# Hand-synchronised cross-attention plus 4-bit FFN kernel: five engine programs with hardware loops, hi/lo float32r matmuls and aliased buffers

A Trainium2 kernel in raw Bass, reviewed for correctness before it was run.

## The reference

~~~python
import numpy as np
import jax
import jax.numpy as jnp
def _softmax(x, axis=-1):
    return jax.nn.softmax(x, axis=axis)
def _gelu(x):
    return jax.nn.gelu(x, approximate=True)
def _silu(x):
    return jax.nn.silu(x)
def _sigmoid(x):
    return jax.nn.sigmoid(x)
def _layernorm(x, axis=-1, eps=1e-05):
    m = jnp.mean(x, axis=axis, keepdims=True)
    v = jnp.var(x, axis=axis, keepdims=True)
    return (x - m) / jnp.sqrt(v + eps)
def _scatter_add(tgt, idx, src, axis=0):
    return tgt.at[idx].add(src)
def _segment_sum(src, seg, n):
    return jax.ops.segment_sum(src, seg, n)
kernel_name = 'mk_xattn_ffn_d1_seqx_r4_da8483'
def setup_inputs(seed: int=0):
    np.random.seed(seed)
    _w = jnp.asarray
    def _rec_inputs():
        import jax
        import jax.numpy as jnp
        _rk = jax.random.key(seed)
        x = -7.109e-05 + 0.9999 * jax.random.normal(jax.random.fold_in(_rk, 1), (8, 256, 1024), jnp.float32)
        _lenS = 256 - jax.random.randint(jax.random.fold_in(_rk, 7), (8,), 0, max(1, 256 // 4) + 1, jnp.int32)
        _lenS2 = 256 - jax.random.randint(jax.random.fold_in(_rk, 8), (8,), 0, max(1, 256 // 4) + 1, jnp.int32)
        _ctx_4096P = jax.random.normal(jax.random.fold_in(_rk, 11), (8, 16, 1024), jnp.float32)
        _ctx_4096c = jax.random.dirichlet(jax.random.fold_in(_rk, 511), 0.3 * jnp.ones((16,), jnp.float32), (8, 256))
        _ctx_4096t = jnp.einsum('bsk,bkd->bsd', _ctx_4096c, _ctx_4096P)
        _ctx_4096t = _ctx_4096t * jax.lax.rsqrt(jnp.mean(jnp.square(_ctx_4096t)) + 1e-12) * 0.953939
        ctx_4096 = -2.6191e-05 + 0.999952 * (_ctx_4096t + 0.3 * jax.random.normal(jax.random.fold_in(_rk, 611), (8, 256, 1024), jnp.float32))
        return (x, ctx_4096)
    x, ctx_4096 = _rec_inputs()
    def _L0_xattn_setup():
        import jax, jax.numpy as jnp
        import numpy as np
        TEXT_DIM = 1024
        FEATURE_DIM = 1024
        def _xavier_uniform(key, shape):
            fan_in, fan_out = (shape[1], shape[0])
            limit = float(np.sqrt(6.0 / (fan_in + fan_out)))
            return jax.random.uniform(key, shape, jnp.float32, -limit, limit)
        key = jax.random.key(seed)
        k1, k2, k3, k4 = jax.random.split(key, 4)
        text = jax.random.normal(k1, (8, 512, TEXT_DIM), jnp.float32)
        features = jax.random.normal(k2, (8, 144, FEATURE_DIM), jnp.float32)
        Wq = _xavier_uniform(k3, (FEATURE_DIM, TEXT_DIM))
        bq = jnp.zeros((FEATURE_DIM,), jnp.float32)
        Wk = _xavier_uniform(k4, (FEATURE_DIM, FEATURE_DIM))
        bk = jnp.zeros((FEATURE_DIM,), jnp.float32)
        return {'text': text, 'features': features, 'Wq': Wq, 'bq': bq, 'Wk': Wk, 'bk': bk}
    _L0_xattn_all = _L0_xattn_setup()
    _L0_xattn_in = {k: v for k, v in _L0_xattn_all.items() if k in ('Wq', 'bq', 'Wk', 'bk')}
    del _L0_xattn_all
    def _L0_ffn_setup():
        import jax, jax.numpy as jnp
        import numpy as np
        BITS = 4
        GROUPSIZE = 128
        INF = 1024
        OUTF = 1024
        MAXQ = (1 << BITS) - 1
        key = jax.random.key(seed)
        k0, k1, k2, k3, k4 = jax.random.split(key, 5)
        x = jax.random.normal(k0, (4, 512, INF), dtype=jnp.float32)
        qweight = jax.random.randint(k1, (INF // 32 * BITS, OUTF), 0, 2147483647, dtype=jnp.int32)
        qzeros = jax.random.randint(k2, (INF // GROUPSIZE, OUTF // 32 * BITS), 0, 2147483647, dtype=jnp.int32)
        scales = jax.random.uniform(k3, (INF // GROUPSIZE, OUTF), dtype=jnp.float32, minval=0.005, maxval=0.02)
        bias = jax.random.normal(k4, (OUTF,), dtype=jnp.float32) * 0.01
        g_idx = (jnp.arange(INF) // GROUPSIZE).astype(jnp.int32)
        return {'x': x, 'qweight': qweight, 'qzeros': qzeros, 'scales': scales, 'bias': bias, 'g_idx': g_idx}
    _L0_ffn_all = _L0_ffn_setup()
    _L0_ffn_in = {k: v for k, v in _L0_ffn_all.items() if k in ('qweight', 'qzeros', 'scales', 'bias', 'g_idx')}
    del _L0_ffn_all
    return {'x': x, 'ctx_4096': ctx_4096, 'L0_xattn_Wq': _L0_xattn_in['Wq'], 'L0_xattn_bq': _L0_xattn_in['bq'], 'L0_xattn_Wk': _L0_xattn_in['Wk'], 'L0_xattn_bk': _L0_xattn_in['bk'], 'L0_ffn_qweight': _L0_ffn_in['qweight'], 'L0_ffn_qzeros': _L0_ffn_in['qzeros'], 'L0_ffn_scales': _L0_ffn_in['scales'], 'L0_ffn_bias': _L0_ffn_in['bias'], 'L0_ffn_g_idx': _L0_ffn_in['g_idx']}
def reference(x, ctx_4096, L0_xattn_Wq, L0_xattn_bq, L0_xattn_Wk, L0_xattn_bk, L0_ffn_qweight, L0_ffn_qzeros, L0_ffn_scales, L0_ffn_bias, L0_ffn_g_idx):
    import jax
    import jax.numpy as jnp
    def _L0_xattn_ref(text, features, Wq, bq, Wk, bk):
        import jax, jax.numpy as jnp
        import numpy as np
        TEXT_DIM = 1024
        FEATURE_DIM = 1024
        def _xavier_uniform(key, shape):
            fan_in, fan_out = (shape[1], shape[0])
            limit = float(np.sqrt(6.0 / (fan_in + fan_out)))
            return jax.random.uniform(key, shape, jnp.float32, -limit, limit)
        Q = jnp.einsum('btx,dx->btd', text, Wq) + bq
        K = jnp.einsum('bpx,dx->bpd', features, Wk) + bk
        scale = 1.0 / jnp.sqrt(jnp.asarray(K.shape[-1], K.dtype))
        scores = jnp.einsum('btd,bpd->btp', Q, K) * scale
        attn = jax.nn.softmax(scores, axis=-1)
        attended = jnp.einsum('btp,bpd->btd', attn, features)
        return attended
    def _L0_ffn_ref(x, qweight, qzeros, scales, bias, g_idx):
        import jax, jax.numpy as jnp
        import numpy as np
        BITS = 4
        GROUPSIZE = 128
        INF = 1024
        OUTF = 1024
        MAXQ = (1 << BITS) - 1
        shifts = jnp.arange(0, 32, BITS, dtype=jnp.int32)
        zeros = (qzeros[:, :, None] >> shifts[None, None, :] & MAXQ) + 1
        zeros = zeros.reshape(scales.shape).astype(scales.dtype)
        w = qweight[:, None, :] >> shifts[None, :, None] & MAXQ
        w = w.reshape(-1, qweight.shape[1])
        wbin = jnp.where(w > 0, jnp.asarray(1.0, scales.dtype), jnp.asarray(-1.0, scales.dtype))
        weights = scales[g_idx] * (wbin - zeros[g_idx])
        out = x.reshape(-1, x.shape[-1]) @ weights
        out = out.reshape(x.shape[:-1] + (weights.shape[1],)) + bias
        return out
    x = x + _L0_xattn_ref(_layernorm(x, axis=-1), ctx_4096, L0_xattn_Wq, L0_xattn_bq, L0_xattn_Wk, L0_xattn_bk)
    x = x + _L0_ffn_ref(_layernorm(x, axis=-1), L0_ffn_qweight, L0_ffn_qzeros, L0_ffn_scales, L0_ffn_bias, L0_ffn_g_idx)
    return x
_drawn_inputs = setup_inputs
def setup_inputs(seed=0):
    import zlib
    import numpy as np
    out = dict(_drawn_inputs(seed))
    spreads = {'L0_xattn_bq': (0.0, 0.441), 'L0_xattn_bk': (0.0, 0.8)}
    factors = {'L0_ffn_bias': 8.0}
    for name, (base, spread) in spreads.items():
        noise = np.random.default_rng([zlib.crc32(name.encode()), seed]).standard_normal(out[name].shape)
        drawn = base * np.exp(spread * noise) if base else spread * noise
        out[name] = jnp.asarray(drawn.astype(out[name].dtype))
    for name, factor in factors.items():
        out[name] = (out[name] * factor).astype(out[name].dtype)
    return out
~~~

## The kernel

A first version; none has passed the check yet.

The kernel computes layer norm, cross-attention and a dequantised FFN for 8 batches of 256 rows in one launch. It folds the two projections into one matrix `Wq^T Wk`, held as a high and a low float32r part, so each product is three fast matmuls with nearly fp32 accuracy. While that matrix is built, VectorE unpacks the 4-bit weights, fetching scales and zero points with a one-hot matmul. Each engine runs its own loops, software-pipelined over batches and then over 128-row tiles, with counted semaphores and initial credits.

~~~python
from contextlib import ExitStack
import concourse.bass as bass
from concourse import mybir
ALU = mybir.AluOpType
ACT = mybir.ActivationFunctionType
AX_X = mybir.AxisListType.X
F32 = mybir.dt.float32
F32R = mybir.dt.float32r
BF16 = mybir.dt.bfloat16
I32 = mybir.dt.int32
P = 128
HALF = 512
EPS = 1e-5
NIB = 4
MASK = (1 << NIB) - 1
QUADRANTS = (0, 32, 64)
def wait(eng, sem, value):
    if not (isinstance(value, int) and value <= 0):
        eng.wait_ge(sem, value)
class Order:
    def __init__(self, eng, sem):
        self.eng, self.sem, self.base, self.k = eng, sem, 0, 0
    def link(self, ins):
        ins.then_inc(self.sem, 1)
        self.k += 1
        self.eng.wait_ge(self.sem, self.base + self.k)
    def link_apart(self, ins, passed):
        self.link(ins)
        self.eng.sem_inc(passed, 1)
    def enter(self, turn, per_turn):
        self.start, self.per_turn = self.base + self.k, per_turn
        self.base, self.k = self.start + turn * per_turn, 0
    def leave(self, turns):
        assert self.k == self.per_turn, (self.k, self.per_turn)
        self.base, self.k = self.start + turns * self.per_turn, 0
def xattn_ffn_kernel(nc, x, ctx, Wq, bq, Wk, bk, qweight, qzeros, scales, bias, g_idx, out):
    B, S, D = x.shape
    G = scales.shape[0]
    assert ctx.shape == x.shape and S == 2 * P and D == 2 * HALF and bq.shape[0] == D
    NB = D // P
    QT = S // P
    PACK = 32 // NIB
    assert NB == PACK == 8 and qweight.shape[0] == P
    SCALE = 1.0 / float(D) ** 0.5
    TILES = B * QT
    x_rows = x.rearrange("b (t p) d -> b p t d", p=P)
    ctx_rows = ctx.rearrange("b (t p) d -> b p t d", p=P)
    out_tiles = out.rearrange("b (t p) d -> (b t) p d", p=P)
    wq_rows = Wq.rearrange("(p c) i -> p c i", c=NB)
    wk_rows = Wk.rearrange("(p c) j -> p c j", c=NB)
    x1_dram = nc.dram_tensor("x1_scratch", [B * QT, P, D], F32).ap()
    x1_batches = x1_dram.rearrange("(b t) p d -> b p t d", t=QT)
    with ExitStack() as stack:
        def sb(name, shape, dt):
            return stack.enter_context(nc.sbuf_tensor(name, shape, dt))
        def sem(name):
            return stack.enter_context(nc.semaphore(name))
        proj_hi = sb("proj_hi", [P, NB, D], F32R)
        proj_lo = sb("proj_lo", [P, NB, D], F32R)
        shared = sb("shared", [P, 16 * D], F32R)
        def part(n, *dims):
            v = shared[:, n * 2 * D:(n + 1) * 2 * D]
            return v.rearrange("p (a n) -> p a n", a=dims[0])
        wk_hi = shared[:, 0:NB * D].rearrange("p (c j) -> p c j", c=NB)
        wk_lo = shared[:, NB * D:2 * NB * D].rearrange("p (c j) -> p c j", c=NB)
        xT_hi, xT_lo = part(0, NB), part(1, NB)
        tT_hi, tT_lo = part(2, NB), part(3, NB)
        cT_hi, cT_lo = part(4, NB), part(5, NB)
        cn_hi, cn_lo = part(6, QT), part(7, QT)
        yT_hi = [shared[:, (2 * i) * D:(2 * i + 1) * D] for i in range(2)]
        yT_lo = [shared[:, (2 * i + 1) * D:(2 * i + 2) * D] for i in range(2)]
        wf = sb("wf", [P, NB, D], F32)
        xin = sb("xin", [P, QT, D], F32)
        cin = sb("cin", [P, QT, D], F32)
        xres = sb("xres", [P, QT, D], F32)
        prob = sb("prob", [P, QT, S], F32)
        wq_pt = sb("wq_pt", [P, 2 * D], F32R)
        wq_hi = wq_pt[:, 0:D].rearrange("p (c i) -> p c i", c=NB)
        wq_lo = wq_pt[:, D:2 * D].rearrange("p (c i) -> p c i", c=NB)
        pT_hi = wq_pt[:, 0:QT * S].rearrange("p (k q) -> p k q", k=QT)
        pT_lo = wq_pt[:, D:D + QT * S].rearrange("p (k q) -> p k q", k=QT)
        wrow = sb("wrow", [P, D], F32)
        packed = wrow[:, :].bitcast(I32)
        nibble = prob[:, :, :].rearrange("p a b -> p (a b)").bitcast(I32)
        KT = QUADRANTS[-1] + G
        gid = sb("gid", [KT, D], BF16)
        s3_all = sb("s3", [P, D], BF16)
        s3 = s3_all[0:KT, :]
        zz = sb("zz", [KT, D], BF16)
        onehot = sb("onehot", [KT, P], BF16)
        ident = sb("ident", [P, P], F32)
        pid = sb("pid", [KT, 1], F32)
        pidi = sb("pidi", [KT, 1], I32)
        bcols = sb("bcols", [P, 2, NB], F32)
        bhl = sb("bhl", [P, 2, NB, 2], F32R)
        ucol = sb("ucol", [P, NB], F32)
        wcol = sb("wcol", [P, NB], F32)
        bb = sb("bb", [P, NB], F32)
        bsum = sb("bsum", [P, 2], F32)
        stats = sb("stats", [P, QT, 2, 6], F32)
        mv = sb("mv", [P, QT, 2], F32)
        rstd = sb("rstd", [P, QT], F32)
        power = sb("power", [P, QT], F32)
        cnew = sb("cnew", [P, QT], F32)
        ccur = sb("ccur", [P, QT], F32)
        rmax = sb("rmax", [P, QT], F32)
        nmax = sb("nmax", [P, QT], F32)
        ebias = sb("ebias", [P, QT], F32)
        esum = sb("esum", [P, QT], F32)
        rsum = sb("rsum", [P, QT], F32)
        ones2 = sb("ones2", [P, 2], F32)
        bank = [stack.enter_context(nc.psum_tensor(f"bank{i}", [P, HALF], F32)) for i in range(8)]
        s_small = sem("small_loaded")
        s_tab = [sem(f"table_loaded{i}") for i in range(3)]
        s_const = sem("constants_made")
        s_wkl = [sem(f"wk_loaded{i}") for i in range(4)]
        s_wkhi, s_wklo = sem("wk_hi"), sem("wk_lo")
        s_wql = [sem(f"wq_loaded{i}") for i in range(2)]
        s_wqhi, s_wqlo, s_wqused = sem("wq_hi"), sem("wq_lo"), sem("wq_used")
        s_m, s_mhi, s_mlo = sem("proj_summed"), sem("proj_hi_done"), sem("proj_lo_done")
        s_wcol = sem("wcol_done")
        s_bhl, s_tbl, s_oh = sem("bias_parts"), sem("tables_made"), sem("onehot_made")
        s_g, s_w = sem("gathered"), sem("weights_half_made")
        s_u, s_wr, s_wrow, s_cons = sem("u_summed"), sem("wrow_summed"), sem("wrow_copied"), sem("u_beta_done")
        s_xl, s_stat, s_rstd, s_xn = sem("x_loaded"), sem("ln_stats"), sem("ln_rstd"), sem("xn_done")
        s_xtr, s_xhi, s_xlo = sem("xn_transposed"), sem("xT_hi_done"), sem("xT_lo_done")
        s_cl, s_ctr, s_chi, s_clo = sem("ctx_loaded"), sem("ctx_transposed"), sem("cT_hi_done"), sem("cT_lo_done")
        s_t, s_thi, s_tlo = sem("t_step"), sem("tT_hi_done"), sem("tT_lo_done")
        s_sc, s_eb, s_e = sem("scored"), sem("exp_bias"), sem("exp_done")
        s_ptr, s_phi, s_plo = sem("prob_transposed"), sem("pT_hi_done"), sem("pT_lo_done")
        s_cnhi, s_cnlo = sem("cn_hi_done"), sem("cn_lo_done")
        s_pv, s_x1, s_xrl, s_x1st = sem("pv_summed"), sem("x1_done"), sem("xres_loaded"), sem("x1_stored")
        s_dot = sem("row_terms")
        s_whi, s_wlo, s_wlo2 = sem("w_hi_done"), sem("w_lo_first_half"), sem("w_lo_second_half")
        s_yl = [sem(f"x1_loaded{i}") for i in range(4)]
        s_bias = sem("bias_loaded")
        s_ystat, s_yrstd, s_yn, s_yb = sem("y_stats"), sem("y_rstd"), sem("yn_done"), sem("x1_plus_bias")
        s_ytr, s_yhi, s_ylo = sem("yn_transposed"), sem("yT_hi_done"), sem("yT_lo_done")
        s_ff, s_o = sem("ffn_summed"), sem("out_done")
        s_st = [sem(f"out_stored{i}") for i in range(4)]
        s_dve, s_act, s_pool = sem("vector_order"), sem("scalar_order"), sem("gpsimd_order")
        s_pass = sem("wait_passed")
        wk_stage = [cin[:, 0, :], cin[:, 1, :], xin[:, 0, :], xin[:, 1, :]]
        wq_stage = [xres[:, i, :].rearrange("p (c i) -> p c i", c=NB) for i in range(2)]
        y_slot = [xin[:, 0, :], xin[:, 1, :], cin[:, 0, :], cin[:, 1, :]]
        yn_slot = [wrow[:, :], xres[:, 0, :]]
        bias_rows = xres[:, 1, :]
        gid_i = wf[0:KT, 7, :].bitcast(I32)
        gid_f = wf[0:KT, 6, :]
        sc_f = wf[0:KT, 5, :]
        qz = wf[0:G, 3, 0:P].bitcast(I32)
        qz_n = wf[0:G, 2, :].bitcast(I32)
        LOOP_M = NB // 2 - 1
        UNROLL = 4
        LOOP_F = TILES // UNROLL - 1
        MCRED = 4
        WCRED = 2
        block = stack.enter_context(nc.Block())
        NU = NB // 2
        x_unit_after = {2: 0, 4: 1, 6: 2}
        c_unit_after = {3: 0, 4: 1, 5: 2, 6: 3}
        def blocks(u):
            return slice(2 * u, 2 * u + 2)
        def flat(v):
            return v.rearrange("p a n -> p (a n)")
        @block.sync
        def _(sp):
            for r, row in enumerate((bq, bk)):
                sp.dma_start(bcols[:, r, :], row.rearrange("(p c) -> p c", c=NB)).then_inc(s_small, 16)
            def load_wq(b, slot):
                sp.dma_start(wq_stage[slot], wq_rows[:, :, bass.ds(b * P, P)]).then_inc(s_wql[slot], 16)
            load_wq(0, 0)
            for c in range(NB):
                if c >= 4:
                    sp.wait_ge(s_wklo, c - 3)
                sp.dma_start(wk_stage[c % 4], wk_rows[:, c, :]).then_inc(s_wkl[c % 4], 16)
                if c == 3:
                    load_wq(1, 1)
                    sp.wait_ge(s_const, 5)
                    for q in QUADRANTS:
                        sp.dma_start(gid_i[q:q + G, :], g_idx.rearrange("(o n) -> o n", o=1).broadcast_to([G, D])
                                     ).then_inc(s_tab[0], 16)
                        sp.dma_start(sc_f[q:q + G, :], scales).then_inc(s_tab[1], 16)
                    sp.dma_start(qz, qzeros).then_inc(s_tab[2], 16)
                    sp.dma_start(packed, qweight).then_inc(s_tab[2], 16)
            sp.wait_ge(s_wklo, NB)
            sp.dma_start(xin[:, :, :], x_rows[0]).then_inc(s_xl, 16)
            sp.dma_start(cin[:, :, :], ctx_rows[0]).then_inc(s_cl, 16)
            def wq_turn(b, slot):
                sp.wait_ge(s_wqlo, 2 * b + 2)
                load_wq(b + 2, slot)
            with sp.Fori(0, LOOP_M) as k:
                wq_turn(2 * k, 0)
                wq_turn(2 * k + 1, 1)
            def load_x(b):
                wait(sp, s_xtr, NU * b)
                wait(sp, s_dot, b)
                sp.dma_start(xin[:, :, :], x_rows[b]).then_inc(s_xl, 16)
            def batch(b, ahead=2):
                if not (isinstance(b, int) and b == 0):
                    wait(sp, s_x1st, 16 * (b - 1))
                    sp.dma_start(xres[:, :, :], x_rows[b - 1]).then_inc(s_xrl, 16)
                if ahead == 2:
                    load_x(b + 2)
                if ahead == 0:
                    sp.wait_ge(s_xtr, NU * B)
                    sp.wait_ge(s_dot, B)
                    for t in range(2):
                        sp.dma_start(y_slot[t], x1_dram[t]).then_inc(s_yl[t], 16)
                if not (isinstance(b, int) and b == 0):
                    sp.wait_ge(s_x1, 4 * b)
                    sp.dma_start(x1_batches[b - 1], xres[:, :, :]).then_inc(s_x1st, 16)
                if ahead >= 1:
                    sp.wait_ge(s_cnlo, 4 * b + 4)
                    sp.wait_ge(s_ctr, NU * b + NU)
                    sp.dma_start(cin[:, :, :], ctx_rows[b + 1]).then_inc(s_cl, 16)
            load_x(1)
            sp.wait_ge(s_wqlo, 2 * NB)
            batch(0)
            with sp.Fori(1, B - 2) as b:
                batch(b)
            batch(B - 2, ahead=1)
            batch(B - 1, ahead=0)
            sp.wait_ge(s_cnlo, 4 * B)
            sp.wait_ge(s_ctr, NU * B)
            sp.dma_start(y_slot[2], x1_dram[2]).then_inc(s_yl[2], 16)
            sp.wait_ge(s_x1st, 16 * (B - 1))
            sp.dma_start(xres[:, :, :], x_rows[B - 1]).then_inc(s_xrl, 16)
            sp.wait_ge(s_x1, 4 * B)
            sp.dma_start(x1_batches[B - 1], xres[:, :, :]).then_inc(s_x1st, 16)
            sp.wait_ge(s_x1st, 16 * B)
            sp.dma_start(bias_rows, bias.rearrange("(o n) -> o n", o=1).broadcast_to([P, D])).then_inc(s_bias, 16)
            def tile(k, j, ahead):
                if ahead:
                    s = (j + 3) % UNROLL
                    wait(sp, s_st[s], 16 * k if j == 0 else 16 * (k + 1))
                    sp.dma_start(y_slot[s], x1_dram[UNROLL * k + j + 3]).then_inc(s_yl[s], 16)
                sp.wait_ge(s_o, 2 * (UNROLL * k + j) + 2 + MCRED)
                sp.dma_start(out_tiles[UNROLL * k + j], y_slot[j]).then_inc(s_st[j], 16)
            with sp.Fori(0, LOOP_F) as k:
                for j in range(UNROLL):
                    tile(k, j, True)
            for j in range(UNROLL):
                tile(LOOP_F, j, j == 0)
            for j in range(UNROLL):
                sp.wait_ge(s_st[j], 16 * (LOOP_F + 1))
        @block.gpsimd
        def _(pool):
            order = Order(pool, s_pool)
            order.link(pool.memset(ident[:, :], 0.0))
            pool.affine_select(out=ident[:, :], in_=ident[:, :], compare_op=ALU.not_equal, fill=1.0,
                               base=0, pattern=[[-1, P]], channel_multiplier=1).then_inc(s_const, 1)
            pool.memset(power[:, :], -0.5).then_inc(s_const, 1)
            pool.memset(ones2[:, :], 1.0).then_inc(s_const, 1)
            pool.memset(gid_i, 0).then_inc(s_const, 1)
            pool.memset(sc_f, 0.0).then_inc(s_const, 1)
            pool.memset(zz[:, :], 0.0).then_inc(s_const, 1)
            order.link(pool.memset(pidi[:, :], 0))
            for q in QUADRANTS:
                order.link(pool.iota(pidi[q:q + G, :], [[0, 1]], base=0, channel_multiplier=1))
            pool.sem_inc(s_const, 1)
            def rsqrt(n, stat, var, done, made):
                pool.wait_ge(stat, n)
                pool.tensor_tensor(made, var, power[:, 0:made.shape[1]], ALU.pow).then_inc(done, 1)
            pool.wait_ge(s_tab[1], 16 * len(QUADRANTS))
            order.link(pool.tensor_tensor(sc_f, sc_f, sc_f, ALU.add))
            order.link(pool.tensor_copy(s3, sc_f))
            for lo, hi in ((32, 64), (64, KT), (64, KT)):
                order.link(pool.tensor_tensor(sc_f[lo:hi, :], sc_f[lo:hi, :], s3[lo:hi, :], ALU.subtract))
                order.link(pool.tensor_copy(s3[lo:hi, :], sc_f[lo:hi, :]))
            pool.sem_inc(s_tbl, 1)
            pool.wait_ge(s_const, 6)
            rsqrt(1, s_stat, mv[:, :, 1], s_rstd, rstd[:, :])
            rsqrt(2, s_stat, mv[:, :, 1], s_rstd, rstd[:, :])
            def batch(b, ahead=2):
                for h in range(2 * QT):
                    kt, cols = h // 2, slice(h % 2 * HALF, (h % 2 + 1) * HALF)
                    pool.wait_ge(s_cnhi, QT * b + kt + 1)
                    pool.tensor_tensor(cn_lo[:, kt, cols], cin[:, kt, cols], cn_hi[:, kt, cols].bitcast(F32),
                                       ALU.subtract).then_inc(s_cnlo, 1)
                    if h == 1 and ahead == 2:
                        rsqrt(b + 3, s_stat, mv[:, :, 1], s_rstd, rstd[:, :])
            batch(0)
            with pool.Fori(1, B - 2) as b:
                batch(b)
            batch(B - 2, ahead=1)
            def tile_rsqrt(t):
                rsqrt(t + 1, s_ystat, mv[:, 0, 1:2], s_yrstd, rstd[:, 0:1])
            tile_rsqrt(0)
            batch(B - 1, ahead=0)
            for t in range(NB // 2, NB):
                pool.wait_ge(s_whi, t + 1)
                pool.tensor_tensor(proj_lo[:, t, :], wf[:, t, :], proj_hi[:, t, :].bitcast(F32),
                                   ALU.subtract).then_inc(s_wlo2, 1)
            def add_bias(t, j):
                pool.wait_ge(s_yn, t + 1)
                pool.tensor_tensor(y_slot[j], y_slot[j], bias_rows, ALU.add).then_inc(s_yb, 1)
            tile_rsqrt(1)
            pool.wait_ge(s_bias, 16)
            def tile(k, j, ahead=True):
                add_bias(UNROLL * k + j, j)
                if ahead:
                    tile_rsqrt(UNROLL * k + j + 2)
            with pool.Fori(0, LOOP_F) as k:
                for j in range(UNROLL):
                    tile(k, j)
            for j in range(UNROLL):
                tile(LOOP_F, j, j < 2)
        @block.scalar
        def _(act):
            def copy(out_, in_):
                return act.activation(out_, in_, ACT.Copy)
            act.wait_ge(s_small, 32)
            copy(bhl[:, :, :, 0], bcols[:, :, :]).then_inc(s_bhl, 1)
            def wq_split(b, slot, n_loaded, h, first=False):
                cs = slice(4 * h, 4 * h + 4)
                if h == 0:
                    act.wait_ge(s_wql[slot], n_loaded)
                if not first:
                    act.wait_ge(s_wqused, 2 * b - 1 + h)
                copy(wq_hi[:, cs, :], wq_stage[slot][:, cs, :]).then_inc(s_wqhi, 1)
            wq_split(0, 0, 16, 0, first=True)
            wq_split(0, 0, 16, 1, first=True)
            for c in range(NB):
                act.wait_ge(s_wkl[c % 4], 16 * (c // 4 + 1))
                copy(wk_hi[:, c, :], wk_stage[c % 4]).then_inc(s_wkhi, 1)
            def proj(k, par, last=False):
                b = 2 * k + par
                for h in range(2):
                    if not last:
                        wq_split(b + 1, 1 - par, 16 * (k + 1 + par), h)
                for h in range(2):
                    act.wait_ge(s_m, 2 * b + h + 1)
                    copy(proj_hi[:, b, h * HALF:(h + 1) * HALF], bank[2 * par + h][:, :]).then_inc(s_mhi, 1)
            with act.Fori(0, LOOP_M) as k:
                proj(k, 0)
                proj(k, 1)
            proj(LOOP_M, 0)
            proj(LOOP_M, 1, last=True)
            def x_hi(b, u):
                act.wait_ge(s_xtr, NU * b + u + 1)
                wait(act, s_t, NB * (b - 1) + 2 * u + 2)
                copy(flat(xT_hi[:, blocks(u), :]), bank[5][:, :]).then_inc(s_xhi, 1)
            def c_hi(b, u):
                act.wait_ge(s_ctr, NU * b + u + 1)
                wait(act, s_sc, b)
                copy(flat(cT_hi[:, blocks(u), :]), bank[6][:, :]).then_inc(s_chi, 1)
            act.wait_ge(s_wr, 1)
            copy(wrow[:, 0:HALF], bank[0][:, :]).then_inc(s_wrow, 1)
            copy(wrow[:, HALF:D], bank[1][:, :]).then_inc(s_wrow, 1)
            for u in range(NU):
                x_hi(0, u)
            def p_hi(b):
                act.wait_ge(s_ptr, b + 1)
                wait(act, s_pv, 4 * b)
                copy(pT_hi.rearrange("p k q -> p (k q)"), bank[4][:, :]).then_inc(s_phi, 1)
            def exps(b):
                act.wait_ge(s_eb, b + 1)
                wait(act, s_ptr, b)
                wait(act, s_x1, 4 * b)
                for q in range(QT):
                    act.activation(prob[:, q, :], bank[4][:, q * S:(q + 1) * S], ACT.Exp, bias=ebias[:, q:q + 1],
                                   scale=SCALE, accum_out=esum[:, q:q + 1]).then_inc(s_e, 1)
            def batch(b, ahead=2):
                first = isinstance(b, int) and b == 0
                for i in range(NB):
                    if i == 1 and not first:
                        p_hi(b - 1)
                    if ahead and i in x_unit_after:
                        x_hi(b + 1, x_unit_after[i])
                    if i in c_unit_after:
                        c_hi(b, c_unit_after[i])
                act.wait_ge(s_t, NB * b + NB)
                if first:
                    act.wait_ge(s_cons, 2)
                for j in range(NB):
                    act.activation(tT_hi[:, j, :], bank[j // 2][:, j % 2 * S:(j % 2 + 1) * S], ACT.Identity,
                                   bias=ucol[:, j:j + 1]).then_inc(s_thi, 1)
                if ahead:
                    x_hi(b + 1, NU - 1)
                wait(act, s_pv, 4 * b)
                act.wait_ge(s_cl, 16 * (b + 1))
                for kt in range(QT):
                    copy(cn_hi[:, kt, :], cin[:, kt, :]).then_inc(s_cnhi, 1)
                exps(b)
            batch(0)
            with act.Fori(1, B - 2) as b:
                batch(b)
            batch(B - 2, ahead=1)
            batch(B - 1, ahead=0)
            for t in range(NB):
                copy(proj_hi[:, t, :], wf[:, t, :]).then_inc(s_whi, 1)
                if t == 1:
                    p_hi(B - 1)
            def y_hi(t, par):
                for h in range(2):
                    act.wait_ge(s_ytr, 2 * t + h + 1)
                    wait(act, s_ff, 2 * (t - 1))
                    copy(yT_hi[par][:, h * HALF:(h + 1) * HALF], bank[4 + 2 * par + h][:, :]).then_inc(s_yhi, 1)
            act.wait_ge(s_pv, 4 * B)
            y_hi(0, 0)
            with act.Fori(0, LOOP_F) as k:
                for j in range(UNROLL):
                    y_hi(UNROLL * k + j + 1, (j + 1) % 2)
            for j in range(UNROLL - 1):
                y_hi(UNROLL * LOOP_F + j + 1, (j + 1) % 2)
        @block.vector
        def _(dve):
            order = Order(dve, s_dve)
            dve.sem_inc(s_mlo, MCRED)
            dve.sem_inc(s_o, MCRED)
            dve.sem_inc(s_wcol, WCRED)
            def low(out_, full, hi, done):
                return dve.tensor_tensor(out_, full, hi.bitcast(F32), ALU.subtract).then_inc(done, 1)
            def wq_split(b, slot, h):
                cs = slice(4 * h, 4 * h + 4)
                dve.wait_ge(s_wqhi, 2 * b + h + 1)
                low(wq_lo[:, cs, :], wq_stage[slot][:, cs, :], wq_hi[:, cs, :], s_wqlo)
            def wk_split(c):
                dve.wait_ge(s_wkhi, c + 1)
                low(wk_lo[:, c, :], wk_stage[c % 4], wk_hi[:, c, :], s_wklo)
            dve.wait_ge(s_bhl, 1)
            low(bhl[:, :, :, 1], bcols[:, :, :], bhl[:, :, :, 0], s_bhl)
            wq_split(0, 0, 0)
            wq_split(0, 0, 1)
            for c in range(NB):
                wk_split(c)
            order.link(dve.tensor_tensor(bb[:, :], bcols[:, 0, :], bcols[:, 1, :], ALU.mult))
            dve.tensor_reduce(bsum[:, 0:1], bb[:, :], AX_X, ALU.add).then_inc(s_cons, 1)
            dve.wait_ge(s_const, 7)
            order.link(dve.tensor_copy(pid[:, :], pidi[:, :]))
            dve.wait_ge(s_tab[0], 16 * len(QUADRANTS))
            order.link(dve.tensor_scalar(gid_f, gid_i, 0.0, float(G), ALU.is_lt, ALU.mult))
            order.link(dve.tensor_tensor(gid_f, gid_f, gid_i, ALU.add))
            order.link(dve.tensor_scalar(gid[:, :], gid_f, 0.0, float(G - 1), ALU.max, ALU.min))
            dve.wait_ge(s_tab[2], 32)
            zn = qz_n.rearrange("g (c s) -> g c s", s=PACK)
            for s in range(PACK):
                ins = dve.tensor_scalar(zn[:, :, s], qz, NIB * s, MASK, ALU.logical_shift_right, ALU.bitwise_and)
            order.link(ins)
            dve.tensor_scalar(zz[0:G, :], qz_n, 2.0, 0.5, ALU.add, ALU.mult).then_inc(s_tbl, 1)
            gid_t = gid[:, :].rearrange("g (q t) -> g t q", t=PACK)
            def pick(t):
                wait(dve, s_g, 2 * t)
                dve.tensor_scalar(onehot[:, :], gid_t[:, t, :], pid[:, 0:1], None, ALU.is_equal).then_inc(s_oh, 1)
            pick(0)
            def weights(t, par, h):
                cols = slice(h * HALF, (h + 1) * HALF)
                order.link(dve.tensor_scalar(nibble, packed[:, cols], NIB * par, MASK,
                                             ALU.logical_shift_right, ALU.bitwise_and))
                dve.wait_ge(s_g, 2 * t + h + 1)
                order.link(dve.scalar_tensor_tensor(out=wf[:, t, cols], in0=nibble, scalar=0.0, in1=bank[4][:, :],
                                                    op0=ALU.not_equal, op1=ALU.subtract))
                dve.tensor_tensor(wf[:, t, cols], wf[:, t, cols], bank[5][:, :], ALU.mult).then_inc(s_w, 1)
            def proj(k, par, last=False):
                b = 2 * k + par
                weights(b, par, 0)
                if not last:
                    wq_split(b + 1, 1 - par, 0)
                weights(b, par, 1)
                if not last:
                    pick(b + 1)
                if par:
                    order.link(dve.tensor_single_scalar(packed, packed, 2 * NIB, ALU.logical_shift_right))
                if not last:
                    wq_split(b + 1, 1 - par, 1)
                for h in range(2):
                    dve.wait_ge(s_mhi, 2 * b + h + 1)
                    cols = slice(h * HALF, (h + 1) * HALF)
                    low(proj_lo[:, b, cols], bank[2 * par + h][:, :], proj_hi[:, b, cols], s_mlo)
                dve.wait_ge(s_wqused, 2 * b + 2)
                dve.tensor_reduce(wcol[:, bass.ds(b, 1)], bank[6 + par][:, 0:2], AX_X, ALU.add).then_inc(s_wcol, 1)
            with dve.Fori(0, LOOP_M) as k:
                order.enter(k, 9)
                proj(k, 0)
                proj(k, 1)
            order.leave(LOOP_M)
            def ln_stats(b):
                dve.wait_ge(s_xl, 16 * (b + 1))
                for t in range(QT):
                    for h in range(2):
                        ins = dve.bn_stats(stats[:, t, h, :], xin[:, t, h * HALF:(h + 1) * HALF])
                order.link_apart(ins, s_pass)
                for t in range(QT):
                    ins = dve.bn_aggr(mv[:, t, :], stats[:, t, :, :].rearrange("p h s -> p (h s)"))
                order.link(ins)
                dve.tensor_scalar(mv[:, :, 1], mv[:, :, 1], EPS, None, ALU.add).then_inc(s_stat, 1)
            def ln_apply(b):
                dve.wait_ge(s_rstd, b + 1)
                for t in range(QT):
                    dve.tensor_scalar(xin[:, t, :], xin[:, t, :], mv[:, t, 0:1], rstd[:, t:t + 1],
                                      ALU.subtract, ALU.mult).then_inc(s_xn, 1)
            ln_stats(0)
            proj(LOOP_M, 0)
            ln_apply(0)
            proj(LOOP_M, 1, last=True)
            dve.wait_ge(s_u, 1)
            dve.tensor_reduce(ucol[:, :], bank[6][:, 16:32].rearrange("p (j two) -> p j two", two=2),
                              AX_X, ALU.add).then_inc(s_cons, 1)
            dve.wait_ge(s_wr, 1)
            dve.tensor_copy(bsum[:, 1:2], bank[2][:, 0:1]).then_inc(s_cons, 1)
            dve.wait_ge(s_cons, 3)
            def x_lo(b, u):
                dve.wait_ge(s_xhi, NU * b + u + 1)
                low(flat(xT_lo[:, blocks(u), :]), bank[5][:, :], flat(xT_hi[:, blocks(u), :]), s_xlo)
            def c_lo(b, u):
                dve.wait_ge(s_chi, NU * b + u + 1)
                low(flat(cT_lo[:, blocks(u), :]), bank[6][:, :], flat(cT_hi[:, blocks(u), :]), s_clo)
            def p_lo(b):
                dve.wait_ge(s_phi, b + 1)
                low(pT_lo.rearrange("p k q -> p (k q)"), bank[4][:, :], pT_hi.rearrange("p k q -> p (k q)"), s_plo)
            def row_terms(b):
                dve.wait_ge(s_xn, QT * (b + 1))
                for t in range(QT):
                    order.link(dve.tensor_tensor_reduce(s3_all[:, :], xin[:, t, :], wrow[:, :], 1.0, 0.0,
                                                        ALU.mult, ALU.add, cnew[:, t:t + 1]))
                dve.sem_inc(s_dot, 1)
            for u in range(NU):
                x_lo(0, u)
            dve.wait_ge(s_wrow, 2)
            row_terms(0)
            ln_stats(1)
            ln_apply(1)
            def softmax_bias(b):
                dve.wait_ge(s_sc, b + 1)
                order.link(dve.tensor_reduce(rmax[:, :], bank[4][:, :].rearrange("p (q s) -> p q s", q=QT), AX_X, ALU.max))
                order.link(dve.tensor_tensor(nmax[:, :], rmax[:, :], ccur[:, :], ALU.add))
                order.link(dve.tensor_scalar(nmax[:, :], nmax[:, :], -SCALE, None, ALU.mult))
                dve.scalar_tensor_tensor(out=ebias[:, :], in0=ccur[:, :], scalar=SCALE, in1=nmax[:, :],
                                         op0=ALU.mult, op1=ALU.add).then_inc(s_eb, 1)
            def residual(b, first=None):
                order.link(dve.reciprocal(rsum[:, :], esum[:, :]))
                dve.wait_ge(s_xrl, 16 * (b + 1))
                for g in range(4):
                    q, cols = g // 2, slice(g % 2 * HALF, (g % 2 + 1) * HALF)
                    dve.wait_ge(s_pv, 4 * b + g + 1)
                    dve.scalar_tensor_tensor(out=xres[:, q, cols], in0=bank[7 - g % 2][:, :], scalar=rsum[:, q:q + 1],
                                             in1=xres[:, q, cols], op0=ALU.mult, op1=ALU.add).then_inc(s_x1, 1)
            def y_stats(t, j, turn):
                dve.wait_ge(s_yl[j], 16 * (turn + 1))
                for h in range(2):
                    ins = dve.bn_stats(stats[:, 0, h, :], y_slot[j][:, h * HALF:(h + 1) * HALF])
                order.link_apart(ins, s_pass)
                order.link(dve.bn_aggr(mv[:, 0, :], stats[:, 0, :, :].rearrange("p h s -> p (h s)")))
                dve.tensor_scalar(mv[:, 0, 1:2], mv[:, 0, 1:2], EPS, None, ALU.add).then_inc(s_ystat, 1)
            def y_apply(t, j):
                dve.wait_ge(s_yrstd, t + 1)
                wait(dve, s_ytr, 2 * (t - 1))
                dve.tensor_scalar(yn_slot[j % 2].rearrange("p (t q) -> p q t", t=PACK),
                                  y_slot[j].rearrange("p (q t) -> p q t", t=PACK), mv[:, 0, 0:1], rstd[:, 0:1],
                                  ALU.subtract, ALU.mult).then_inc(s_yn, 1)
            def batch(b, ahead=2):
                first = isinstance(b, int) and b == 0
                wait(dve, s_eb, b)
                order.link(dve.tensor_scalar(ccur[:, :], cnew[:, :], bsum[:, 1:2], None, ALU.add))
                for i in range(NB):
                    if i == 1 and not first:
                        p_lo(b - 1)
                    if ahead and i in x_unit_after:
                        x_lo(b + 1, x_unit_after[i])
                    if i == 2 and ahead:
                        row_terms(b + 1)
                    if i == 2 and not ahead:
                        y_stats(0, 0, 0)
                        y_apply(0, 0)
                    if i in c_unit_after:
                        c_lo(b, c_unit_after[i])
                for j in range(NB):
                    dve.wait_ge(s_thi, NB * b + 2 * (j // 2) + 2)
                    dve.scalar_tensor_tensor(out=tT_lo[:, j, :], in0=bank[j // 2][:, j % 2 * S:(j % 2 + 1) * S],
                                             scalar=ucol[:, j:j + 1], in1=tT_hi[:, j, :].bitcast(F32),
                                             op0=ALU.add, op1=ALU.subtract).then_inc(s_tlo, 1)
                if ahead:
                    x_lo(b + 1, NU - 1)
                if not first:
                    dve.wait_ge(s_e, QT * b)
                    residual(b - 1)
                if ahead == 2:
                    ln_stats(b + 2)
                    ln_apply(b + 2)
                softmax_bias(b)
            batch(0)
            with dve.Fori(1, B - 2) as b:
                order.enter(b - 1, 9)
                batch(b)
            order.leave(B - 3)
            batch(B - 2, ahead=1)
            batch(B - 1, ahead=0)
            def w_lo(t):
                dve.wait_ge(s_whi, t + 1)
                low(proj_lo[:, t, :], wf[:, t, :], proj_hi[:, t, :], s_wlo)
            def y_lo(t, par):
                for h in range(2):
                    dve.wait_ge(s_yhi, 2 * t + h + 1)
                    cols = slice(h * HALF, (h + 1) * HALF)
                    low(yT_lo[par][:, cols], bank[4 + 2 * par + h][:, :], yT_hi[par][:, cols], s_ylo)
            w_lo(0)
            p_lo(B - 1)
            for t in range(1, NB // 2):
                w_lo(t)
            dve.wait_ge(s_e, QT * B)
            residual(B - 1)
            y_lo(0, 0)
            y_stats(1, 1, 0)
            dve.wait_ge(s_x1st, 16 * B)
            y_apply(1, 1)
            def tile(k, j, ahead=2):
                t = UNROLL * k + j
                if ahead >= 1:
                    y_lo(t + 1, (j + 1) % 2)
                if ahead >= 2:
                    y_stats(t + 2, (j + 2) % UNROLL, k + (j + 2) // UNROLL)
                    y_apply(t + 2, (j + 2) % UNROLL)
                dve.wait_ge(s_yb, t + 1)
                for h in range(2):
                    dve.wait_ge(s_ff, 2 * t + h + 1)
                    cols = slice(h * HALF, (h + 1) * HALF)
                    dve.tensor_tensor(y_slot[j][:, cols], bank[2 * (j % 2) + h][:, :], y_slot[j][:, cols],
                                      ALU.add).then_inc(s_o, 1)
            with dve.Fori(0, LOOP_F) as k:
                order.enter(k, 2 * UNROLL)
                for j in range(UNROLL):
                    tile(k, j)
            order.leave(LOOP_F)
            for j in range(UNROLL):
                tile(LOOP_F, j, ahead=min(2, UNROLL - 1 - j))
        @block.tensor
        def _(pe):
            def three(out_, a_hi, a_lo, b_hi, b_lo, start, stop):
                pe.matmul(out_, a_hi, b_hi, start=start, stop=False, skip_group_check=True)
                pe.matmul(out_, a_hi, b_lo, start=False, stop=False, skip_group_check=True)
                return pe.matmul(out_, a_lo, b_hi, start=False, stop=stop, skip_group_check=True)
            def gather(t, h):
                cols = slice(h * HALF, (h + 1) * HALF)
                if h == 0:
                    pe.wait_ge(s_oh, t + 1)
                wait(pe, s_w, 2 * t + h)
                pe.matmul(bank[4][:, :], onehot[:, :], zz[:, cols], start=True, stop=True)
                pe.matmul(bank[5][:, :], onehot[:, :], s3[:, cols], start=True, stop=True).then_inc(s_g, 1)
            pe.wait_ge(s_bhl, 2)
            def proj(k, par):
                b = 2 * k + par
                for h in range(2):
                    pe.wait_ge(s_mlo, 2 * b + h + 1)
                for c in range(NB):
                    if c % 4 == 0:
                        pe.wait_ge(s_wqlo, 2 * b + c // 4 + 1)
                    pe.wait_ge(s_wklo, c + 1)
                    if c == 4:
                        pe.wait_ge(s_tbl, 2)
                        gather(b, 0)
                    for h in range(2):
                        cols = slice(h * HALF, (h + 1) * HALF)
                        ins = three(bank[2 * par + h][:, :], wq_hi[:, c, :], wq_lo[:, c, :],
                                    wk_hi[:, c, cols], wk_lo[:, c, cols], c == 0, c == NB - 1)
                        if c == NB - 1:
                            ins.then_inc(s_m, 1)
                    if c == 0:
                        pe.wait_ge(s_wcol, b + 1)
                    wsum = bank[6 + par][:, 0:2]
                    pe.matmul(wsum, wq_hi[:, c, :], bhl[:, 1, c, :], start=c == 0, stop=False, skip_group_check=True)
                    ins = pe.matmul(wsum, wq_lo[:, c, :], bhl[:, 1, c, :], start=False, stop=c == NB - 1,
                                    skip_group_check=True)
                    if c % 4 == 3:
                        ins.then_inc(s_wqused, 1)
                gather(b, 1)
            with pe.Fori(0, LOOP_M) as k:
                proj(k, 0)
                proj(k, 1)
            proj(LOOP_M, 0)
            proj(LOOP_M, 1)
            pe.wait_ge(s_wcol, NB - 1 + WCRED)
            for j in range(NB):
                for c in range(NB):
                    o = bank[6][:, 16 + 2 * j:18 + 2 * j]
                    pe.matmul(o, wk_hi[:, c, j * P:(j + 1) * P], bhl[:, 0, c, :], start=c == 0, stop=False,
                              skip_group_check=True)
                    ins = pe.matmul(o, wk_lo[:, c, j * P:(j + 1) * P], bhl[:, 0, c, :], start=False, stop=c == NB - 1,
                                    skip_group_check=True)
            ins.then_inc(s_u, 1)
            pe.wait_ge(s_const, 6)
            pe.wait_ge(s_wcol, NB + WCRED)
            pe.wait_ge(s_cons, 1)
            pe.wait_ge(s_mlo, 2 * NB + MCRED)
            for i in range(NB):
                pe.matmul(bank[i // 4][:, i % 4 * P:(i % 4 + 1) * P], wcol[:, i:i + 1].broadcast_to([P, P]), ident[:, :],
                          start=True, stop=True)
            pe.matmul(bank[2][:, 0:2], bsum[:, 0:1].broadcast_to([P, P]), ones2[:, :], start=True, stop=True)\
                .then_inc(s_wr, 1)
            def x_tr(b, u):
                if u == 0:
                    pe.wait_ge(s_xn, QT * (b + 1))
                wait(pe, s_xlo, NU * b + u)
                for i in range(2):
                    for t in range(QT):
                        o, f = i * S + t * P, (2 * u + i) * P
                        ins = pe.transpose(bank[5][:, o:o + P], xin[:, t, f:f + P], ident[:, :])
                ins.then_inc(s_xtr, 1)
            def c_tr(b, u):
                if u == 0:
                    pe.wait_ge(s_cl, 16 * (b + 1))
                    wait(pe, s_x1, 4 * (b - 1))
                wait(pe, s_clo, NU * b + u)
                for i in range(2):
                    for t in range(QT):
                        o, f = i * S + t * P, (2 * u + i) * P
                        ins = pe.transpose(bank[6][:, o:o + P], cin[:, t, f:f + P], ident[:, :])
                ins.then_inc(s_ctr, 1)
            def p_tr(b):
                pe.wait_ge(s_e, QT * (b + 1))
                for kt in range(QT):
                    for q in range(QT):
                        o = kt * S + q * P
                        ins = pe.transpose(bank[4][:, o:o + P], prob[:, q, kt * P:(kt + 1) * P], ident[:, :])
                ins.then_inc(s_ptr, 1)
            def pv(b, last=False):
                pe.wait_ge(s_plo, b + 1)
                pe.wait_ge(s_cnlo, 4 * (b + 1))
                for g in range(4):
                    q, cols = g // 2, slice(g % 2 * HALF, (g % 2 + 1) * HALF)
                    if g == 1:
                        pe.wait_ge(s_clo, NU * (b + 2) if not last else NU * B)
                    if g >= 2:
                        pe.wait_ge(s_x1, 4 * b + g - 1)
                    elif g == 0:
                        wait(pe, s_x1, 4 * b)
                    for kt in range(QT):
                        ins = three(bank[7 - g % 2][:, :], pT_hi[:, kt, q * P:(q + 1) * P], pT_lo[:, kt, q * P:(q + 1) * P],
                                    cn_hi[:, kt, cols], cn_lo[:, kt, cols], kt == 0, kt == QT - 1)
                    ins.then_inc(s_pv, 1)
            def scores(b):
                pe.wait_ge(s_clo, NU * (b + 1))
                wait(pe, s_plo, b)
                for j in range(NB):
                    pe.wait_ge(s_tlo, NB * b + j + 1)
                    for q in range(QT):
                        qs = slice(q * P, (q + 1) * P)
                        ins = three(bank[4][:, q * S:(q + 1) * S], tT_hi[:, j, qs], tT_lo[:, j, qs],
                                    cT_hi[:, j, :], cT_lo[:, j, :], j == 0 and q == 0, j == NB - 1)
                ins.then_inc(s_sc, 1)
            for u in range(NU):
                x_tr(0, u)
            pe.wait_ge(s_cons, 3)
            pe.wait_ge(s_wrow, 2)
            def batch(b, ahead=2):
                first = isinstance(b, int) and b == 0
                wait(pe, s_tlo, NB * b)
                for i in range(NB):
                    pe.wait_ge(s_xlo, NU * b + i // 2 + 1)
                    for j in range(NB):
                        js = slice(j * P, (j + 1) * P)
                        ins = three(bank[j // 2][:, j % 2 * S:(j % 2 + 1) * S], proj_hi[:, i, js], proj_lo[:, i, js],
                                    xT_hi[:, i, :], xT_lo[:, i, :], i == 0 and j % 2 == 0, i == NB - 1)
                    ins.then_inc(s_t, 1)
                    if i == 1 and not first:
                        p_tr(b - 1)
                    if ahead and i in x_unit_after:
                        x_tr(b + 1, x_unit_after[i])
                    if i in c_unit_after:
                        c_tr(b, c_unit_after[i])
                if ahead:
                    x_tr(b + 1, NU - 1)
                if not first:
                    pv(b - 1)
                scores(b)
            batch(0)
            with pe.Fori(1, B - 2) as b:
                batch(b)
            batch(B - 2, ahead=1)
            batch(B - 1, ahead=0)
            def y_tr(t, par):
                pe.wait_ge(s_yn, t + 1)
                wait(pe, s_ylo, 2 * (t - 1))
                for h in range(2):
                    for n in range(4):
                        ins = pe.transpose(bank[4 + 2 * par + h][:, n * P:(n + 1) * P],
                                           yn_slot[par][:, (4 * h + n) * P:(4 * h + n + 1) * P], ident[:, :])
                    ins.then_inc(s_ytr, 1)
            p_tr(B - 1)
            pv(B - 1, last=True)
            pe.wait_ge(s_plo, B)
            y_tr(0, 0)
            def ffn(k, j, ahead=True):
                t, par = UNROLL * k + j, j % 2
                for h in range(2):
                    cols = slice(h * HALF, (h + 1) * HALF)
                    pe.wait_ge(s_o, 2 * t + h + 1)
                    for n in range(NB):
                        if h == 0 and n % 4 == 0:
                            pe.wait_ge(s_ylo, 2 * t + n // 4 + 1)
                        if h == 0 and j == 0:
                            pe.wait_ge(*((s_wlo, n + 1) if n < NB // 2 else (s_wlo2, n + 1 - NB // 2)))
                        ns = slice(n * P, (n + 1) * P)
                        ins = three(bank[2 * par + h][:, :], yT_hi[par][:, ns], yT_lo[par][:, ns],
                                    proj_hi[:, n, cols], proj_lo[:, n, cols], n == 0, n == NB - 1)
                    ins.then_inc(s_ff, 1)
                    if h == 0 and ahead:
                        if j == 0 and not isinstance(k, int):
                            pe.wait_ge(s_x1, 4 * B)
                        y_tr(t + 1, 1 - par)
            with pe.Fori(0, LOOP_F) as k:
                for j in range(UNROLL):
                    ffn(k, j)
            for j in range(UNROLL):
                ffn(LOOP_F, j, j < UNROLL - 1)
_INS = ['x', 'ctx_4096', 'L0_xattn_Wq', 'L0_xattn_bq', 'L0_xattn_Wk', 'L0_xattn_bk', 'L0_ffn_qweight',
        'L0_ffn_qzeros', 'L0_ffn_scales', 'L0_ffn_bias', 'L0_ffn_g_idx']
def kernel(**inputs):
    import numpy as np
    import concourse.bacc as bacc
    from concourse.bass_utils import run_bass_kernel_spmd
    nc = bacc.Bacc("TRN2", target_bir_lowering=False, num_devices=1)
    arrays, args = {}, []
    for name in _INS:
        a = np.ascontiguousarray(inputs[name])
        arrays[f"in_{name}"] = a
        args.append(nc.dram_tensor(f"in_{name}", a.shape, mybir.dt.from_np(a.dtype), kind="ExternalInput").ap())
    out = nc.dram_tensor("out", arrays["in_x"].shape, F32, kind="ExternalOutput").ap()
    xattn_ffn_kernel(nc, *args, out)
    return run_bass_kernel_spmd(nc, [arrays], core_ids=[0]).results[0]["out"]
~~~

## The check

The check is the build for the chip, then a run in the instruction-level simulator with its race detector on. The run must end, and the outputs must be finite and agree with the reference within bounds. The ways it can end:

A. it passes
B. a data race: two accesses to the same memory (SBUF, PSUM or DRAM) that nothing orders, a PSUM bank conflict among them
C. a semaphore race: a wait that different increments can meet, or an increment or clear that is not ordered with a wait and can change what the wait sees
D. deadlock or hang: instructions wait on each other for ever, whether the build finds the cycle, the simulator stops, or the run times out
E. NaN or inf turns up in an output or on the way
F. wrong values: finite, but they differ from the reference by more than the check allows
G. a read of memory that was never written or still holds another tile's data, or an access out of bounds
H. the build refuses the kernel: no space, an operand or instruction that the hardware rules do not allow, or a check of the builder such as low-precision accumulation
I. the chip stops the program with an error

## The review, before the run

**Space.** The four large tensors take 160 KiB per partition. `xin`, `cin`, `xres` add 24, `wq_pt` 8, `wrow` 4, `prob` 2, the bf16 tables 6, and the rest under 2. The total is about 205.6 KiB, against roughly 208 usable by the Trainium skill's page "SBUF — State Buffer". It fits with little to spare. PSUM is exactly eight banks.

**Credits.** `s_mlo` starts at 4, so PE's `2 * b + h + 1` means the low parts of b-2 are read. `s_wcol` starts at 2 and `b + 1` means column b-2 is reduced. `s_o` starts at 4, and the store's `+ MCRED` accounts for it. All three are right.

**VectorE order counter.**
- Projection trip: 4 + 4 links, plus 1 for the `packed` shift, is 9.
- Batch trip: 1 + 2 + 1 + 2 + 3 is 9.
- FFN trip: 2 × 4 is 8.
- These match `enter`; the loops make 3, 5 and 3 turns, matching `leave`.

**Banks.**
- Banks 0-3: PE waits `s_tlo` at `NB * b`. The low pass waits for both ScalarE reads of a bank through `2 * (j // 2) + 2`.
- Bank 4 passes from scores to exp (`s_eb`), to transposes (`s_e`), to copies (`s_ptr`), to the next scores (`s_plo`).
- Bank 5 is released by `s_xlo`.
- Bank 6 alternates between context transposes and `pv`. `s_clo >= NU * (b + 2)` guards one direction and `s_x1 >= 4 * (b - 1)` the other.
- In the FFN, banks 6/7 wait for `s_x1 >= 4 * B` before the first odd tile.

**Accumulation.** Two 256-column groups share a bank, and only the first sets `start` (`i == 0 and j % 2 == 0`). The skill's PSUM page says that this clears the bits of the whole bank, so the second group overwrites and then adds. Correct. In `scores`, `j == 0 and q == 0` works the same way.

**Reused SBUF.**
- `shared`: `xT` replaces `wk` only after `s_xtr`, which follows the `ucol` matmuls in PE order.
- `wrow`: ScalarE writes after `s_wr`, which follows `s_wcol >= 10` and so the last use of `packed`.
- `xin` reloads after `s_xtr` and `s_dot`; `cin` after `s_cnlo` and `s_ctr`.
- `proj_hi` becomes FFN weights after `s_t` reaches 64.
- `xres[:, 1, :]` takes the bias after `s_x1st` reaches 128.
- The x1 rows for tiles 0-1 are read after `s_x1st >= 96`, so those stores have landed.

**DMA semaphores.** Either one transfer is in flight per semaphore or the wait takes the full sum (32, 48). No partial count can satisfy a wait.

**Deadlock.** The tightest point is the last batch. GpSimd waits in `tile_rsqrt(0)` before `cn_lo` of batch 7. VectorE reaches `y_stats(0, 0, 0)` needing only `p_lo(6)` and `s_yl[0]`; `pv(6)` needs `s_cnlo >= 28`, already given. No cycle. In batch b, `pv(b-1)` and `residual(b-1)` alternate through `s_x1` and `s_pv` without either needing a later step.

**Same-engine reads.** Real dependences are linked, including `rsum`, `nmax`, `mv`, `nibble` and `pid`. `ccur` is protected by `wait(dve, s_eb, b)`.

**Uninitialised bytes.** Rows 8-31 and 40-63 of the gather tables are memset. There `pid` and `gid` are both 0, so `onehot` is 1 against zero rows and contributes nothing.

**Values.** `2s * (ind - (z + 2) / 2)` equals `s * (±1 - (z + 1))`. Three bf16 parts carry the scale. Row `8p + t` agrees between `gid_t`, `wf` and the permuted `yn_slot`. The `bk` terms cancel in softmax, as they should. Unnormalised exp is divided by `esum` at the residual.

**Least trust.** The builder's rules rather than the schedule. `tensor_tensor_reduce` dumps into bf16 `s3_all` while summing into fp32 `cnew`. Many waits take register expressions inside loops. GpSimd runs `ALU.pow` and writes float32r. Two-column float32r matmuls and a broadcast stationary operand must also be accepted. Nothing shown refuses them.

A 58, B 9, C 4, D 5, E 2, F 6, G 3, H 12, I 1.

Forecast: A.

## The result

The version passed the check.

## Why

No earlier try and no run with a part left out is shown. The pass says that the whole holds; what follows is read from the code, and every slip named is not run.

**Shared accumulation banks.** Two 256-column groups live in one bank, and PE passes `i == 0 and j % 2 == 0` as `start`. The second group finds its bits clear, overwrites, and then adds. With `i == 0` alone, the start of each odd j would clear the bits of its even neighbour. At i = 1 that neighbour would overwrite instead of add, and lose its i = 0 product.

**Two readers of one bank.** ScalarE makes `tT_hi` and VectorE makes `tT_lo` from the same banks 0-3. VectorE waits for `NB * b + 2 * (j // 2) + 2`, so both ScalarE reads of the bank are over. A wait for `NB * b + j + 1` would let VectorE read the first half while ScalarE reads the second. The Trainium skill's page "PSUM — Partial Sum Buffer" counts two reads by different engines on one bank and quadrant at the same time as a collision.

**Credits.** `s_mlo` and `s_o` start at 4, and PE waits for `2 * b + h + 1` and `2 * t + h + 1`. Less the credit, that is half h of the block or tile two earlier, the last user of the bank. The store adds `+ MCRED`; without it, it could send a tile two tiles too early.

**The last batch.** In VectorE's code `y_stats(0, 0, 0)` stands at i = 2, before `residual(b - 1)`. In the sync engine's code the load into `y_slot[t]` stands before `sp.wait_ge(s_x1, 4 * b)`. In that batch the waits ahead of the load are `s_x1st` at 96, `s_xtr` at 32 and `s_dot` at 8, and they need nothing later than the engines' batch 6. Were the load below that wait, the sync engine would wait for `s_x1` at 28, given by `residual(6)`. VectorE would stand earlier, in `y_stats`, waiting for `s_yl[0]`, which the sync engine had yet to issue. Neither could move.

**Order counters in loops.** The links come to 9, 9 and 8 per trip, as `enter` is told, and `leave` asserts it. The assertion catches a wrong count at build, but not a wrong number of turns. The turns are 3, 5 and 3, matching `Fori(0, 3)`, `Fori(1, 6)` and `Fori(0, 3)`.

**Unwritten rows.** The gather contracts over 72 partitions, of which 24 carry scale rows and 8 carry zero points. The memsets of `gid_i`, `sc_f`, `zz` and `pidi` cover the rest. Without the memset of `zz`, only its first 8 rows would ever be written, and the product would read the others.

**What the evidence does not settle.** `ebias` is `SCALE * ccur - SCALE * (rmax + ccur)`, so `ccur` cancels up to rounding. A moderate finite error in `wcol`, `wrow`, `bsum` or `row_terms` would therefore hardly show in the output. The pass shows that this path is ordered and finite, not that its values are right. Nor does it show how much of the error bound is used.

## On a chip

The pass leaves open whether float32r rounding in the hi parts and the precision of GpSimd's `ALU.pow` match the simulator, and whether the semaphore order holds under real engine timing. That these operations matter rests on the code (`copy(proj_hi...)`, `ALU.pow`); how a chip treats them rests on nothing shown.

## The review in hindsight

The forecast was right. The steps that decided it were the counts with real numbers: links per trip against `enter`, credits against waits, and the hand-overs of banks 4 and 6. The doubt under "Least trust", that the builder might refuse an operand or instruction, is settled by the pass.

Two places stopped short. On the last batch the review says that VectorE needs "only `p_lo(6)` and `s_yl[0]`". It does not follow `s_yl[0]` back to the sync engine, where the load must stand before `sp.wait_ge(s_x1, 4 * b)`. Nor does it say that `pv(6)` waits at g = 1 for `s_clo` at 32, whose `c_lo(7)` units come after `y_apply(0, 0)` in VectorE's code. So `pv(6)` needs more than the `s_cnlo` count named. The conclusion, no cycle, stands once both are followed.

"The `bk` terms cancel in softmax, as they should" is true, but the review does not draw the consequence: a comparison of outputs hardly tests the whole row-term path.

## What to carry to other kernels

In a hand-synchronised kernel, subtract the initial credit from each wait and name the buffer user it then stands for; count links per loop trip the same way. Where a pipeline drains and the next phase starts early, follow each wait back through the code order of every engine, the DMA issuer included. Where accumulation groups that are open at the same time share a PSUM bank and quadrant, check that they use disjoint columns and that only the first matmul issued there sets the start flag; for any PSUM bank, check that no second engine accesses it while another still does. Where a term cancels algebraically, a matching output says little about how that term was computed.
